# A change to a kernel

A Trainium2 kernel in raw Bass for eight cores. Each change is traced through the code before it is run; then its result is given, and at the end why.

## The inputs

From the reference program:

~~~python
kernel_name = 'mk_adaln_d2_jaxref_r8_92a024'
~~~

The reference program's inputs, by name, type and shape, before any split over the cores:

~~~text
L0_attn_x: float32 [2, 1024, 256]
L0_attn_W_DKV: float32 [256, 64]
L0_attn_b_DKV: float32 [64]
L0_attn_W_DQ: float32 [256, 64]
L0_attn_b_DQ: float32 [64]
L0_attn_W_UK: float32 [64, 256]
L0_attn_b_UK: float32 [256]
L0_attn_W_UV: float32 [64, 256]
L0_attn_b_UV: float32 [256]
L0_attn_W_UQ: float32 [64, 256]
L0_attn_b_UQ: float32 [256]
L0_attn_W_KR: float32 [256, 16]
L0_attn_b_KR: float32 [16]
L0_attn_W_QR: float32 [256, 16]
L0_attn_b_QR: float32 [16]
L0_attn_W_O: float32 [256, 256]
L0_attn_b_O: float32 [256]
L0_ffn_gate_w: float32 [32, 256]
L0_ffn_w_gate: float32 [32, 256, 96]
L0_ffn_w_up: float32 [32, 256, 96]
L0_ffn_w_down: float32 [32, 96, 256]
L0_c: float32 [2, 256]
L0_wmod: float32 [256, 1536]
L1_attn_wq: float32 [256, 256]
L1_attn_bq: float32 [256]
L1_attn_wk: float32 [256, 256]
L1_attn_bk: float32 [256]
L1_attn_wv: float32 [256, 256]
L1_attn_bv: float32 [256]
L1_attn_wo: float32 [256, 256]
L1_attn_bo: float32 [256]
L1_ffn_w_gate: float32 [256, 8]
L1_ffn_w_gate_up: float32 [8, 256, 256]
L1_ffn_w_down: float32 [8, 128, 256]
L1_ffn_w_sh_gate_up: float32 [256, 1024]
L1_ffn_w_sh_down: float32 [512, 256]
L1_c: float32 [2, 256]
L1_wmod: float32 [256, 1536]
~~~

## The kernel

This version passes the check below. Parts that the changes do not touch are left out, as marked.

~~~python
from contextlib import ExitStack
import numpy as np
import concourse.bass as bass
from concourse import mybir
F32 = mybir.dt.float32
I32 = mybir.dt.int32
F16 = mybir.dt.float16
BF16 = mybir.dt.bfloat16
ALU = mybir.AluOpType
ACT = mybir.ActivationFunctionType
AX = mybir.AxisListType
CORES = 8
P = 128
B, S, D = 2, 1024, 256
OWN = B * S // CORES
NT, NO = S // P, OWN // P
CH = 512
NC, CT = S // CH, CH // P
KT = D // P
H, DH = 16, 16
G, HG = 4, 4
LAT = 64
LK = LAT + DH + 1
QK = 2 * DH
E0, I0, TOP0 = 32, 96, 8
E1, I1, TOP1, ISH = 8, 128, 2, 512
NF0 = E0 * I0 // P
NF1 = (E1 * I1 + ISH) // P
NSH = ISH // P
WT = 3 * D
VH = DH + 1
VW = H * VH + 16
KVW = D + 2 * (P + 1)
EPS = 1e-5
ROOT_BITS = 0x5F3759DF - (1 << 22) - (1 << 31)
SHIFT_A, SCALE_A, SHIFT_B, SCALE_B = range(4)
HALVES = 2 * G
STEPS = HALVES * NT
UNITS = CT * HG
MAXIMA = HALVES * UNITS
ROW_AT = 6
AFTER = {15: [("project", 1, 1), ("project", 2, 0)], 18: [("project", 2, 1)],
         31: [("project", 3, 0), ("project", 3, 1)]}
AHEAD = 3
BKV_AT, WO_AT, ONES_AT = 7, 12, 9
FIRST, RATE = 7 * HG - 2, 11
PAIRS0, PAIRS1 = NF0 // 2, NF1 // 2 + 1
FREED = [(g + 1) * 2 * HG * S // (4 * WT) for g in range(G)]
def build(nc, a, out):
    with ExitStack() as ctx:
        def sb(name, shape, dt=F32):
            return ctx.enter_context(nc.sbuf_tensor(name, shape, dt))
        def sem(name):
            return ctx.enter_context(nc.semaphore(name))
        psum = ctx.enter_context(nc.psum_tensor("psum", [P, 8 * 512], F32))
        bank = [psum[:, i * 512:(i + 1) * 512] for i in range(8)]
        O_ST = 0
        O_SRCK = O_ST + 2 * G * HG * S * 2
        O_V = O_SRCK + G * 2 * S * 2
        O_CTX = O_V + NT * VW * 4
        O_UP = O_CTX + G * S * 4
        O_W1 = NF0 * 2 * WT * 2
        O_HT = max(O_UP + 2048, O_W1 + (NF1 + 2) * 2 * WT * 2)
        O_XH = O_HT + KT * S * 4
        O_ACT = O_XH + 2 * CT * D * 4
        ARENA = O_ACT + 3 * 2 * CH * 4
        arena = sb("arena", [P, ARENA // 4])
        def part(off, n, dt=F32):
            v = arena[:, off // 4:off // 4 + n * (4 if dt == F32 else 2) // 4]
            return v if dt == F32 else v.bitcast(dt)
        stacks = part(O_ST, G * 2 * HG * S, F16).rearrange("p (g o i t) -> p g o i t", g=G, o=2, i=HG)
        kst, qst = stacks[:, :, 0], stacks[:, :, 1]
        srck = part(O_SRCK, G * 2 * S, F16).rearrange("p (g h t) -> p g h t", g=G, h=2)
        srcq = part(O_CTX, G * 2 * S, F16).rearrange("p (g h t) -> p g h t", g=G, h=2)[:, :, ::-1]
        vals = part(O_V, NT * VW).rearrange("p (t n) -> p t n", t=NT)
        hT = part(O_HT, KT * S).rearrange("p (k t) -> p k t", k=KT)
        xh = part(O_XH, 2 * CT * D).rearrange("p (c t d) -> p c t d", c=2, t=CT)
        wmod = part(O_ST + 32768, 2 * KT * 6 * D).rearrange("p (l k n) -> p l k n", l=2, k=KT)
        scb = part(O_ST + 57344, KT * 2 * P).rearrange("p (k l n) -> p k l n", k=KT, l=2)
        ones = part(O_ST + 57344 + 4096, P)
        wopad = part(O_ACT + 8192, G * D).rearrange("p (g n) -> p g n", g=G)
        mod_rows = part(O_XH, CH)[0:3 * 32]
        mT = part(O_HT + 6144, CH, F16)[0:HG]
        RP = 3 * H
        selB = part(O_HT + 7168, G * P, BF16)[0:RP]
        W0 = part(0, NF0 * 2 * WT, F16).rearrange("p (j h n) -> p j h n", j=NF0, h=2)
        W1 = part(O_W1, (NF1 + 2) * 2 * WT, F16).rearrange("p (j h n) -> p j h n", j=NF1 + 2, h=2)
        O_L1 = CT * KVW * 4 + 64
        kv1 = part(0, CT * KVW).rearrange("p (t n) -> p t n", t=CT)
        wo1 = part(O_L1, KT * D).rearrange("p (k n) -> p k n", k=KT)
        wos1 = part(O_L1 + 2048, KT * D).rearrange("p (k n) -> p k n", k=KT)
        bo1 = part(O_L1 + 6144, D)
        tmpc = xh[:, 1, 0:KT, :]
        tmpa = part(O_L1 + 9216, CT * D)
        tmpb = part(O_L1 + 13312, CT * D)
        kvb = part(O_L1 + 17408, 2 * 136).rearrange("p (h n) -> p h n", h=2)
        assert O_L1 + 17408 + 2 * 136 * 4 <= O_W1
        W0_BELOW = -(-(O_L1 + 7168) // (2 * WT * 2))
        KV1_BELOW = -(-O_L1 // (2 * WT * 2))
        assert W0_BELOW <= WO_AT - AHEAD and KV1_BELOW <= ONES_AT - 2
        x = sb("x", [P, NT, D])
        shared = sb("shared", [P, 4096])
        lat = shared[0:LK, 0:2 * 2 * CH].rearrange("p (c s t) -> p c s t", c=2, s=2)
# ... lines 104 to 126 left out
        routing_d = nc.dram_tensor("routing_d", (E0, CH), F32).ap()
# ... lines 128 to 164 left out
        def o_tok(n, k):
            return tmpa[:, n * D + k * P:n * D + (k + 1) * P]
        KV_BANK = (4, 5, 2, 3)
        def kv_psum(t0, n):
            b = KV_BANK[t0]
            return psum[:, b * 512:(b + n) * 512].rearrange("p (t n) -> p t n", t=n)
        def kv_tile(n):
            return (kv1 if n // CT else kv0)[:, n % CT]
        def key_pair(k):
            return kv0[:, 2 * k:2 * k + 2, 0:D], hT[:, k, CH:2 * CH].rearrange("p (t d) -> p t d", t=2)
        def key_and_query(g, i, k):
            a16 = arena[i * QK:(i + 1) * QK, :].bitcast(F16)
            key = O_SRCK // 2 + (2 * g + (0, 1, 0)[k]) * S
            apart = O_CTX // 2 + (2 * g + (1, 1, 0)[k]) * S - key
            return a16[:, key:key + 2 * apart].rearrange("p (o n) -> p o n", o=2)[:, :, 0:S]
        def ctx_cols(g, lo, n):
            off = (O_CTX + g * 4 * S) // 4 + lo
            return arena[:, off:off + n]
# ... lines 183 to 196 left out
        ln_var, ln_sd, xh_ready, tr_done, hT_ready, h32_ready, hhi_ready, hlo_ready = (
            sem("ln_var"), sem("ln_sd"), sem("xh_ready"), sem("tr_done"), sem("hT_ready"),
            sem("h32_ready"), sem("hhi_ready"), sem("hlo_ready"))
        latps_ready, lat_ready, lat_hi, lat_lo, up_split, up_ready, hi_done, lowps_ready, lo_done, vps_ready, v_done, pool_init = (
            sem("latps_ready"), sem("lat_ready"), sem("lat_hi"), sem("lat_lo"), sem("up_split"), sem("up_ready"),
            sem("hi_done"), sem("lowps_ready"), sem("lo_done"), sem("vps_ready"), sem("v_done"), sem("pool_init"))
        stack_ld = [sem(f"stack_ld{g}") for g in range(G)]
        max_ready, max_free, m_ready, mps_ready, mT_ready, mrow_ld = (
# ... lines 205 to 223 left out
        def halves_before(n, c):
            return KT * (piece(n, c) - NC)
        PIECES = ((0, 0), (0, 1), (1, 0), (1, 1), (2, 0), (2, 1), (2, 2), (3, 0))
        def piece(n, c):
            return PIECES.index((n, c))
        def tiles(n, c):
            return CT if n < 2 or (n, c) == (2, 0) else NO
        def first_tile(n, c):
            return CT + NO * (c - 1) if n == 2 and c else CT * c
        def tiles_through(n, c):
            return sum(tiles(*at) for at in PIECES[:piece(n, c) + 1])
        def tr_bank(n, c, k):
            if n == 1:
                return 6 + k if c else 4 + k
            if n == 2:
                return 6 + k
            return 2 * c + k
        def tr_out(n, c, k):
            at = NO * P if (n, c) == (2, 2) else 0
            return bank[tr_bank(n, c, k)][:, at:at + tiles(n, c) * P]
        def score_slot(h, r, i):
            return h * 32 + r * HG + i + (h + 1) + (1 if r > ROW_AT and h < HALVES - 1 else 0)
        def row_slot(h):
            return 0 if h == 0 else (h - 1) * 32 + (ROW_AT + 1) * HG + h
        slots = []
        for m in range(MAXIMA):
            slots.append(("maximum", m))
            slots += AFTER.get(m, [])
        BEFORE = slots.index(("maximum", UNITS))
        SLOTS_FIRST = slots.index(("maximum", 2 * UNITS)) - BEFORE
        def slots_after(n, i):
            def taken(m):
                first = min(m, FIRST)
                return min(BEFORE + first * SLOTS_FIRST // FIRST + (m - first) * RATE // (5 * HG), len(slots))
            of_step = range(taken(n * HG), taken((n + 1) * HG))
            return {0: of_step[0:1], 3: of_step[1:2], HG: of_step[2:]}.get(i, ())
        def in_step(n):
            return any(slots_after(n, i) for i in range(HG + 1))
        def unit(u):
            kh, rest_ = divmod(u, UNITS // NC)
            return kh, rest_ // 2, rest_ % 2
        SIDE_A, SIDE_B = psum[:, 0:1024], psum[:, 1024:2048]
        def pair(e):
            return psum[:, (4 + 2 * (e % 2)) * 512:(6 + 2 * (e % 2)) * 512]
        LOADS = 3 * HG * 16
# ... lines 269 to 273 left out
        def _(sp):
# ... lines 275 to 278 left out
            sp.dma_start(wd[:, :, :], a["wd"]).then_inc(ld_wd, 16)
            for dst, src in ((b81[0:LK, :], a["b81"]), (pe81, a["pe81"])):
                sp.dma_start(dst, src).then_inc(ld_pe, 16)
            for dst, src in ((up32[0], a["wuq"]), (up32[1], a["wuk"]), (up32[2], a["wuv"])):
                sp.dma_start(dst, src).then_inc(ld_up, 16)
            sp.dma_start(wmod[:, 0, :, 2 * D:6 * D], a["wmod0"][:, :, 2 * D:6 * D]).then_inc(ld_mod[1], 16)
            sp.dma_start(wmod[:, 1], a["wmod1"]).then_inc(ld_mod[2], 16)
            for dst, src in ((bd[:, :], a["bd"]), (bd8[:, :], a["bd8"])):
                sp.dma_start(dst, src).then_inc(ld_const, 16)
            def load_stack(g, k):
                for i in range(HG):
                    sp.dma_start(stacks[k * QK:(k + 1) * QK, g, :, i, :],
                                 key_and_query(g, i, k)).then_inc(stack_ld[g], 16)
            def load_sums(c):
                sp.wait_ge(pv_copied, G * (c + 1))
                for g in range(G):
                    sp.dma_start(sums[32 * g:32 * (g + 1), c, :],
                                 ctx_cols(g, c * CH, CH)[DH:P:32, :]).then_inc(ld_sums[c], 16)
            def load_reciprocals(c):
                sp.wait_ge(rsum_ready, c + 1)
                for k in range(3):
                    sp.dma_start(rT[k * H:(k + 1) * H, c, :], sparts[:, c, k, :]).then_inc(ld_rT[c], 16)
            for g in range(G):
                sp.wait_ge(hi_done, 4 * (g + 1))
                if g == 2:
                    sp.wait_ge(gps_ready, 2)
# ... lines 305 to 307 left out
                load_stack(g, 0)
                sp.wait_ge(lo_done, 4 * (g + 1))
                load_stack(g, 1)
                load_stack(g, 2)
# ... lines 312 to 316 left out
            def load_max_row(h):
                q, g = divmod(h, G)
                sp.wait_ge(mT_ready, h + 1)
                sp.dma_start(qst[96:97, g, :, q * CH:(q + 1) * CH], mT).then_inc(mrow_ld, 16)
# ... lines 321 to 333 left out
            for j in range(NF0):
# ... lines 335 to 337 left out
                if j == WO_AT:
                    sp.wait_ge(moe[0]["down_done"], NF0 + W0_BELOW)
                    for dst, s_ in ((wo1[:, :, :], a["wo1"]), (bo1, a["bo1"])):
                        sp.dma_start(dst, s_).then_inc(ld_l1, 16)
                if j >= AHEAD:
                    sp.wait_ge(moe[0]["wgu_done"], NF0 + j - AHEAD + 1)
# ... lines 344 to 352 left out
        def _(pool):
            v = nc.gpsimd
            v.memset(vals[:, :, :], 1.0).then_inc(pool_init, 1)
            pool.wait_ge(ld_x[1], 16)
            for dst, src in ((gw0[:, :, :], a["gw0"]), (gw1[:, :, :], a["gw1"]), (bq[:, :], a["bq1"])):
                pool.dma_start(dst, src).then_inc(ld_gw, 16)
            pool.wait_ge(ld_up, 3 * 16)
            for k in range(3):
                v.tensor_copy(up16[k][:, 0, :], up32[k]).then_inc(up_split, 1)
                pool.wait_ge(up_split, 2 * k + 1)
                v.tensor_tensor(up16[k][:, 1, :], up32[k], up16[k][:, 0, :], ALU.subtract).then_inc(up_split, 1)
            pool.wait_ge(ld_ident, 16)
            v.tensor_scalar(minus16[:, :], ident[:, :], -1.0, None, ALU.mult)
# ... lines 366 to 381 left out
            for l in range(2):
                gl = gate[:, l].rearrange("p a d -> p (a d)")
                for k, ins in enumerate((lambda: ts(pos, gl, 0.0, None, ALU.is_ge),
                                         lambda: ts(up_, gl, 0.25, None, ALU.max),
                                         lambda: tt(up_, up_, pos, ALU.mult),
# ... lines 387 to 399 left out
            def load_pair(n):
                if n < 2:
                    pool.wait_ge(vps_ready, NT)
                    pool.wait_ge(lat_ready, 2 * NC)
                else:
                    pool.wait_ge(w_split, n - 1)
                src = a["w_moe0"][:, n, :] if n < PAIRS0 else a["w_moe1"][:, n - PAIRS0, :]
                pool.dma_start(stage[:, n % 2, :], src).then_inc(ld_stage[n % 2], 16)
            def split(n):
# ... lines 409 to 411 left out
                pool.wait_ge(ld_stage[n % 2], 16 * (n // 2 + 1))
                pieces = [(k, slice(o, o + D)) for k in range(2) for o in range(0, WT, D)]
                for k, o in pieces:
                    ins = v.tensor_copy(w_h[:, k, o], src[:, k, o])
                ins.then_inc(w_hi, 1)
                pool.wait_ge(w_hi, n + 1)
                for k, o in pieces:
                    ins = v.tensor_tensor(w_l[:, k, o], src[:, k, o], w_h[:, k, o], ALU.subtract)
                ins.then_inc(w_split, 1)
            pool.wait_ge(mrow_ld, 2 * 16)
# ... lines 422 to 435 left out
            v.tensor_tensor(gate[:, 0, 0, :], bo1, gate[:, 1, 0, :], ALU.mult).then_inc(pool_self, 1)
            pool.wait_ge(pool_self, 15)
            pool.wait_ge(xh_ready, 2 * NT + CT)
            for t in range(NO):
                v.tensor_tensor(x[:, t, :], x[:, t, :], gate[:, 0, 0, :], ALU.add).then_inc(xb_ready, 1)
        @block.scalar
        def _(act):
            act.dma_start(ident[:, :], a["ident"]).then_inc(ld_ident, 16)
            act.wait_ge(ld_c, 16)
            nc.scalar.activation(sc[:, :, :].rearrange("p k l -> p (k l)"), cT[:, :], ACT.Silu).then_inc(sc_ready, 1)
            def modulation(l, kind, k):
                return mod[:, l, 2 * kind + k:2 * kind + k + 1]
            def for_latents(c):
                for k in range(KT):
                    act.wait_ge(tr_done, KT * c + k + 1)
                    nc.scalar.activation(hT[:, k, c * CH:(c + 1) * CH], bank[tr_bank(0, c, k)], ACT.Identity,
                                         bias=modulation(0, SHIFT_A, k),
                                         scale=modulation(0, SCALE_A, k)).then_inc(hT_ready, 1)
            def high_halves(n, c, ks=range(KT)):
                l, kind = n // 2, (SCALE_A, SHIFT_A) if n % 2 == 0 else (SCALE_B, SHIFT_B)
                w, lo = tiles(n, c) * P, first_tile(n, c) * P
                for k in ks:
                    act.wait_ge(tr_done, KT * piece(n, c) + k + 1)
                    if k:
                        act.wait_ge(h32_ready, halves_before(n, c) + k)
                    nc.scalar.activation(hhi[:, k, lo:lo + w], tr_out(n, c, k), ACT.Identity,
                                         bias=modulation(l, kind[1], k),
                                         scale=modulation(l, kind[0], k)).then_inc(hhi_ready, 1)
            def norm_sd(n, c):
                t0 = first_tile(n, c)
                t1 = t0 + tiles(n, c)
                act.wait_ge(ln_var, piece(n, c) + 1)
                nc.scalar.activation(sd[:, t0:t1], mv[:, t0:t1, 1], ACT.Sqrt, bias=eps[:, :]).then_inc(ln_sd, 1)
            def lat_cast(c, s_):
                act.wait_ge(lat_ready, 2 * c + s_ + 1)
                nc.scalar.activation(lat16[:, c, s_, 0, :], lat[:, c, s_, :], ACT.Copy).then_inc(lat_hi, 1)
            norm_sd(0, 0)
            act.wait_ge(mod_ready, 1)
            for_latents(0)
            norm_sd(0, 1)
            lat_cast(0, 0)
            for_latents(1)
            nc.scalar.activation(red[:, 0, 0:1], eps[:, :], ACT.Exp)
            lat_cast(0, 1)
            lat_cast(1, 0)
            lat_cast(1, 1)
            def project_high(ps, g, c):
                for o, dst in enumerate((srcq, srck)):
                    act.wait_ge(up_ready, 2 * (2 * g + c) + o + 1)
                    nc.scalar.activation(dst[:, g, 0, c * CH:(c + 1) * CH], ps[:, o * CH:(o + 1) * CH],
                                         ACT.Copy).then_inc(hi_done, 1)
            def project_low(ps, g, c):
                for o, dst in enumerate((srcq, srck)):
                    act.wait_ge(lowps_ready, 2 * (2 * g + c) + o + 1)
                    nc.scalar.activation(dst[:, g, 1, c * CH:(c + 1) * CH], ps[:, o * CH:(o + 1) * CH],
                                         ACT.Copy).then_inc(lo_done, 1)
            def empty_slot(e):
                kind, *at = slots[e]
                if kind == "project":
                    project_high(pair(e), *at)
            def copy_values(ps, j):
                act.wait_ge(pool_init, 1)
                for t in range(CT):
                    act.wait_ge(vps_ready, CT * j + (2 if t < 2 else 4))
                    vt = vals[:, j * CT + t, 0:H * VH].rearrange("p (h e) -> p h e", h=H)
                    nc.scalar.activation(vt[:, :, 0:DH], ps[:, t * D:(t + 1) * D].rearrange("p (h e) -> p h e", h=H),
                                         ACT.Copy).then_inc(v_done, 1)
            def max_row(h):
                act.wait_ge(mps_ready, h + 1)
                if h:
                    act.wait_ge(mrow_ld, h * 16)
                else:
                    act.wait_ge(latps_ready, 2 * NC)
                nc.scalar.activation(mT, bank[row_slot(h) % 3][0:HG, 0:CH // 2].bitcast(F16),
                                     ACT.Copy).then_inc(mT_ready, 1)
                q, g = divmod(h, G)
                if h < 2:
                    act.wait_ge(mT_ready, h + 1)
                    act.dma_start(qst[96:97, g, :, q * CH:(q + 1) * CH], mT).then_inc(mrow_ld, 16)
            def copy_context(h):
                q, g = divmod(h, G)
                act.wait_ge(pv_done, (h + 1) * NT)
                act.wait_ge(stack_ld[g], LOADS)
                nc.scalar.activation(ctx_cols(g, q * CH, CH), bank[3], ACT.Copy).then_inc(pv_copied, 1)
            def router_exp(n, n_exp, nt):
                act.wait_ge(lgs_ready, n + 1)
                nc.scalar.activation(prob[:, 0:nt, 0:n_exp], prob[:, 0:nt, 0:n_exp], ACT.Exp).then_inc(e_ready, 1)
            def router_out(n, n_exp, lo, nt):
                act.wait_ge(wtr_done, n + 1)
                if n == 1:
                    act.wait_ge(moe[0]["wb_ready"], NF0)
                    nc.scalar.activation(wT, bank[7][0:E0, 0:CH], ACT.Copy).then_inc(wT_ready, 1)
                    return
                if n == 2:
                    act.wait_ge(st_routing, 16)
                nc.scalar.activation(w3T[0:3 * n_exp, lo:lo + nt * P],
                                     bank[7][0:3 * n_exp, 0:nt * P // 2].bitcast(BF16), ACT.Copy).then_inc(wT_ready, 1)
            project_high(SIDE_A, 0, 0)
            project_high(SIDE_B, 0, 1)
            project_low(SIDE_A, 0, 0)
            project_low(SIDE_B, 0, 1)
            copy_values(SIDE_A, 0)
            project_high(SIDE_B, 1, 0)
            copy_values(SIDE_A, 1)
            project_low(SIDE_B, 1, 0)
            act.wait_ge(modps_ready, 2)
            nc.scalar.activation(mod_rows, bank[2][0:3 * 32, :], ACT.Copy).then_inc(row_copied, 1)
            for l in range(2):
                act.wait_ge(gps_ready, l + 1)
                nc.scalar.activation(gate[:, l].rearrange("p a d -> p (a d)"), bank[(3, 1)[l]],
                                     ACT.Copy).then_inc(gate_raw, 1)
            max_row(0)
            for e in range(UNITS, BEFORE):
                empty_slot(e)
            act.wait_ge(lat_lo, 2 * NC)
            for n in range(STEPS):
                h, r = divmod(n, NT)
                if n >= 2:
                    act.wait_ge(pv_done, n - 1)
                for i in range(HG):
                    act.wait_ge(s_ready, n * HG + i + 1)
# ... lines 557 to 573 left out
            def key_exp(k):
                keys, place = key_pair(k)
                act.wait_ge(kv_done, 2 * (k + 1))
                nc.scalar.activation(place, keys, ACT.Exp).then_inc(ek_ready, 1)
            def query_features(k):
                act.wait_ge(qps_ready, 1)
                z = bank[7][:, k * OWN:(k + 1) * OWN]
                nc.scalar.activation(qT[:, k, :], z, ACT.Relu, bias=bq[:, k:k + 1])
                nc.scalar.activation(tmpc[:, k, :], z, ACT.Exp, bias=bq[:, k:k + 1]).then_inc(eq_ready, 1)
            def experts(l, nf, n_chunks, w):
                s = moe[l]
                def cast(tau):
                    act.wait_ge(s["wgu_done"], tau + 1)
                    if tau >= 4:
                        act.wait_ge(s["down_done"], tau - 3)
                    nc.scalar.activation(ahi[:, tau % 4, 0:w], wgu[:, tau % 2, 0:w],
                                         ACT.Copy).then_inc(s["hi_ready"], 1)
# ... lines 591 to 645 left out
        def _(pe):
            mm = nc.tensor.matmul
            def modulate(at, n):
                l, m = divmod(n, 8)
                for k in range(KT):
                    ins = mm(at, wmod[:, l, k, m * P:(m + 1) * P], sc[:, k, l:l + 1],
                             start=(k == 0), stop=(k == KT - 1))
                return ins
            def norm_tr(n, c):
                pe.wait_ge(xh_ready, tiles_through(n, c))
                for k in range(KT):
                    for t in range(tiles(n, c)):
                        m = first_tile(n, c) + t
                        ins = nc.tensor.transpose(tr_out(n, c, k)[:, t * P:(t + 1) * P],
                                                  xh[:, m // CT, m % CT, k * P:(k + 1) * P], ident[:, :])
                    ins.then_inc(tr_done, 1)
            def latent(c, s_):
                for k in range(KT):
                    ins = mm(bank[4 + 2 * c + s_][0:LK, :], wd[:, k, s_ * LK:(s_ + 1) * LK],
                             hT[:, k, c * CH:(c + 1) * CH], start=(k == 0), stop=(k == KT - 1))
                ins.then_inc(latps_ready, 1)
            PASSES = ((0, 0), (0, 1), (1, 0))
            def project_half(ps, g, c, s_):
                for o, (hs, hm) in enumerate(PASSES):
                    ins = mm(ps[:, s_ * CH:(s_ + 1) * CH], up16[s_][:, hs, g * P:(g + 1) * P],
                             lat16[:, c, s_, hm, :], start=(o == 0), stop=(o == 2))
                ins.then_inc(up_ready, 1)
            def project(ps, g, c):
                for s_ in range(2):
                    project_half(ps, g, c, s_)
            def project_less_high(ps, g, c):
                for s_, src in enumerate((srcq, srck)):
                    pe.wait_ge(hi_done, 2 * (2 * g + c) + s_ + 1)
                    mm(ps[:, s_ * CH:(s_ + 1) * CH], minus16[:, :], src[:, g, 0, c * CH:(c + 1) * CH], start=False,
                       stop=True, skip_group_check=True).then_inc(lowps_ready, 1)
            def project_values(ps, j, ts):
                for t in ts:
                    for o, (hs, hm) in enumerate(PASSES):
                        ins = mm(ps[:, t * D:(t + 1) * D], lat16[:, j, 1, hs, t * P:(t + 1) * P], up16[2][:, hm, :],
                                 start=(o == 0), stop=(o == 2))
                    ins.then_inc(vps_ready, 1)
            def modulate_rows(k):
                for n in range(3):
                    l, o = divmod(n + 1, 2)
                    ins = mm(bank[2][32 * n:32 * n + 32, :], scb[:, k, l, 0:32],
                             wmod[:, l, k, o * 2 * D:(o + 1) * 2 * D], start=(k == 0), stop=(k == KT - 1))
                if k == KT - 1:
                    ins.then_inc(modps_ready, 1)
            def modulate_gate(l, k):
                ins = mm(bank[(3, 1)[l]], scb[:, k, l, :], wmod[:, l, k, 4 * D:6 * D], start=(k == 0),
                         stop=(k == KT - 1))
                if k == KT - 1:
                    ins.then_inc(gps_ready, 1)
            def maximum(ps, m):
                h, u = divmod(m, UNITS)
                (q, g), (kh, t, j) = divmod(h, G), unit(u)
                if u % (UNITS // NC) == 0 and q == 0:
                    pe.wait_ge(hi_done, 4 * g + 2 * (kh + 1))
                for o in range(2):
                    rows = slice((2 * j + o) * QK, (2 * j + o + 1) * QK)
                    ins = mm(ps[:, o * CH:(o + 1) * CH], srcq[rows, g, 0, q * CH + t * P:q * CH + (t + 1) * P],
                             srck[rows, g, 0, kh * CH:(kh + 1) * CH], start=True, stop=True)
                ins.then_inc(max_ready, 1)
            def fill_slot(e):
                if e >= 2:
                    kind, *at = slots[e - 2]
                    if kind == "project":
                        pe.wait_ge(lo_done, 2 * (2 * at[0] + at[1] + 1))
                    else:
                        pe.wait_ge(max_free, at[0] + 1)
                kind, *at = slots[e]
                if kind == "project":
                    project(pair(e), *at)
                else:
                    maximum(pair(e), *at)
            def keep_clock(operand, b, n):
                for _ in range(n):
                    mm(bank[b], operand[:, 0:P], operand[:, 0:CH], start=True, stop=True)
            pe.wait_ge(zeros_ready, 1)
            keep_clock(hhi[:, 0, :], 7, 20)
            pe.wait_ge(sc_ready, 1)
            pe.wait_ge(ld_mod[0], 16)
            for m in range(4):
                ins = modulate(bank[6][:, m:m + 1], m)
            ins.then_inc(modps_ready, 1)
            pe.wait_ge(ld_ident, 16)
            norm_tr(0, 0)
            keep_clock(hhi[:, 0, :], 7, 6)
            pe.wait_ge(ld_wd, 16)
            pe.wait_ge(hT_ready, KT)
            latent(0, 0)
            norm_tr(0, 1)
            latent(0, 1)
            pe.wait_ge(hT_ready, KT * NC)
            for s_ in range(2):
                latent(1, s_)
            def free_slot(slot):
                if slot < 3:
                    return
                old = slot - 3
                rows = [h for h in range(HALVES) if row_slot(h) <= old]
                if row_slot(rows[-1]) == old:
                    pe.wait_ge(mT_ready, len(rows))
                else:
                    pe.wait_ge(exp_done, old + 1 - len(rows))
            def max_transposes(h):
                slot = row_slot(h)
                free_slot(slot)
                pe.wait_ge(m_ready, h + 1)
                for t in range(CT):
                    ins = nc.tensor.transpose(bank[slot % 3][0:HG, t * P // 2:(t + 1) * P // 2].bitcast(F16),
                                              m16[:, h % 2, t * HG:(t + 1) * HG], id16[:, :])
                ins.then_inc(mps_ready, 1)
            def score(h, r, i):
                q, g = divmod(h, G)
                slot = score_slot(h, r, i)
                free_slot(slot)
                if r == 0 and i == 0:
                    if q == 0:
                        pe.wait_ge(stack_ld[g], LOADS)
                    pe.wait_ge(mrow_ld, 16 * (h + 1))
                mm(bank[slot % 3], kst[0:97, g, i, r * P:(r + 1) * P], qst[0:97, g, i, q * CH:(q + 1) * CH],
                   start=True, stop=True).then_inc(s_ready, 1)
            def values(n):
                h, r = divmod(n, NT)
                g = h % G
                pe.wait_ge(exp_done, HG * (n + 1))
                if n == 0:
                    pe.wait_ge(v_done, NT)
                if r == 0 and h:
                    pe.wait_ge(pv_copied, h)
                for i in range(HG):
                    c = (g * HG + i) * VH
                    ins = mm(bank[3][32 * i:32 * i + 32, :], vals[:, r, c:c + 32], probs[:, r % 2, i, :],
                             start=(r == 0), stop=(r == NT - 1))
                ins.then_inc(pv_done, 1)
            def spread(c, g, b):
                mm(bank[b], selB[:, g * P:(g + 1) * P], rT[:, c, :], start=True, stop=True).then_inc(rb_ready, 1)
            def out_proj(n, b):
                for g in range(G):
                    ins = mm(bank[b][:, 0:D], ctx_cols(g, n * P, P), wos[:, g, :], start=(g == 0), stop=(g == G - 1))
                ins.then_inc(op_ready, 1)
            def logits(n, c, gw, n_exp, b, part=0, parts=1):
                pe.wait_ge(h32_ready, halves_before(n, c) + KT)
                per = tiles(n, c) // parts
                for t in range(part * per, (part + 1) * per):
                    m = first_tile(n, c) + t
                    for k in range(KT):
                        ins = mm(bank[b][:, t * n_exp:(t + 1) * n_exp], hT[:, k, m * P:(m + 1) * P], gw[:, k, :],
                                 start=(k == 0), stop=(k == KT - 1))
                if part == parts - 1:
                    ins.then_inc(lg_ready, 1)
            pe.wait_ge(up_split, 6)
            pe.wait_ge(lat_lo, 2)
            project(SIDE_A, 0, 0)
            pe.wait_ge(lat_lo, 2 * NC - 1)
            project_half(SIDE_B, 0, 1, 0)
            pe.wait_ge(lat_lo, 2 * NC)
            project_half(SIDE_B, 0, 1, 1)
            for m in range(UNITS):
                fill_slot(m)
                if m == 1:
                    pe.wait_ge(const_ready, 1)
                    project_less_high(SIDE_A, 0, 0)
                    project_less_high(SIDE_B, 0, 1)
                if m == 2:
                    pe.wait_ge(lo_done, 2)
                    project_values(SIDE_A, 0, (0, 1))
                if m == 3:
                    project_values(SIDE_A, 0, (2, 3))
                if m in (4, 5):
                    pe.wait_ge(lo_done, 4)
                    project_half(SIDE_B, 1, 0, m - 4)
                if m == 6:
# ... lines 820 to 823 left out
                if m == 8:
                    project_less_high(SIDE_B, 1, 0)
                if m in (9, 10):
                    if m == 9:
                        pe.wait_ge(lo_done, 6)
                        pe.wait_ge(scb_ready, 1)
                        pe.wait_ge(ld_mod[1], 16)
# ... lines 831 to 842 left out
            def router(n, n_exp, nt):
                pe.wait_ge(route_ready, n + 1)
                for t in range(nt):
                    if n == 1:
                        ins = nc.tensor.transpose(bank[7][0:n_exp, t * P:(t + 1) * P], prob[:, t, 0:n_exp], ident[:, :])
                        continue
                    ins = nc.tensor.transpose(bank[7][0:3 * n_exp, t * P // 2:(t + 1) * P // 2].bitcast(BF16),
                                              prob3[:, t, 0:3 * n_exp], idb16[:, :])
                ins.then_inc(wtr_done, 1)
# ... lines 852 to 892 left out
            def biases(b):
                mm(bank[b], ident[:, :], bkv[:, :], start=True, stop=False)
            def keys_values(n, b):
                for o, (k, wh, h) in enumerate(terms1):
                    ins = mm(bank[b], h[:, k, n * P:(n + 1) * P], W1[:, NF1 + k, wh, 0:2 * D],
                             start=(n < CT and o == 0), stop=(o == len(terms1) - 1))
                ins.then_inc(kvps_ready, 1)
            def queries(b):
                for m in range(KT):
                    for o, (k, wh, h) in enumerate(terms1):
                        ins = mm(bank[b][:, m * OWN:(m + 1) * OWN],
                                 W1[:, NF1 + k, wh, 2 * D + m * P:2 * D + (m + 1) * P],
                                 h[:, k, 0:OWN], start=(o == 0), stop=(o == len(terms1) - 1))
                ins.then_inc(qps_ready, 1)
            def keys_values_sum(n0, n1):
                for n in range(n0, n1):
                    for hh in range(2):
                        o = D + hh * (P + 1)
                        ins = mm(bank[hh][:, 0:P + 1], kv_tile(n)[:, hh * P:(hh + 1) * P], kv_tile(n)[:, o:o + P + 1],
                                 start=(n == 0), stop=(n == NT - 1))
                        if n == NT - 1:
                            ins.then_inc(kvb_ps, 1)
            def experts(l, W, nf, n_chunks, w):
                s = moe[l]
                ct = w // P
                def gate_up(c, j):
                    tau, e = c * nf + j, j % 2
                    if l == 1:
                        j = (j - NSH) % nf
                    cols = slice(c * w, (c + 1) * w)
                    if c == 0:
                        pe.wait_ge(w_split, j // 2 + 1 if l == 0 else PAIRS0 + PAIRS1)
                    for which in range(2):
# ... lines 926 to 935 left out
                        terms = [(k, wh, h) for k in range(KT) for wh, h in ((0, hhi), (0, hlo), (1, hhi))]
                        for n, (k, wh, h) in enumerate(terms):
                            o = which * D + k * P
                            ins = mm(bank[b][:, 0:w], W[:, j, wh, o:o + P], h[:, k, cols], start=(n == 0),
                                     stop=(n == len(terms) - 1))
                        ins.then_inc(s[("g_ready", "u_ready")[which]], 1)
# ... lines 942 to 996 left out
                def down(c, j):
# ... lines 998 to 1001 left out
                    jw = (j - NSH) % nf if l == 1 else j
                    for o, (act_h, wh) in enumerate(((ahi, 0), (ahi, 1), (alo, 0))):
                        for t in range(ct):
                            ins = mm(bank[t // 2][:, (t % 2) * D:(t % 2 + 1) * D],
# ... lines 1006 to 1039 left out
            for t in range(2, CT):
                keys_values(CT + t, KV_BANK[t])
            for done, (n0, n1) in enumerate(((CT, CT + 2), (CT + 2, CT + 3), (CT + 3, CT + 4))):
                pe.wait_ge(k_ready, 2 + done + 1)
                keys_values_sum(n0, n1)
# ... lines 1045 to 1065 left out
            keep_clock(W1[:, 0, 0, :], 2, 12)
            norm_tr(3, 0)
            pe.wait_ge(x_new, 2 * NT + NO)
            logits(3, 0, gw1, E1, 6)
            experts(1, W1, NF1, 1, OWN)
        @block.vector
        def _(dve):
            v = nc.vector
            own = [0]
            def step(ins):
                own[0] += 1
                ins.then_inc(dve_self, 1)
                dve.wait_ge(dve_self, own[0])
            v.memset(hhi[:, 0, :], 0.0).then_inc(zeros_ready, 1)
            step(v.memset(eps[:, :], EPS))
            def stats(n, c):
                t0 = first_tile(n, c)
                t1 = t0 + tiles(n, c)
                for t in range(t0, t1):
                    ins = v.bn_stats(st6[:, t, :], x[:, t, :])
                step(ins)
                for t in range(t0, t1):
                    ins = v.bn_aggr(mv[:, t, :], st6[:, t, :])
                ins.then_inc(ln_var, 1)
                if (n, c) == (1, 0):
                    dve.wait_ge(ln_var, piece(n, c) + 1)
            def inverse_root(cols):
                half, y, t = sd[:, cols], rs[:, cols], st6[:, cols, 0]
                step(v.tensor_scalar(half, mv[:, cols, 1], EPS, 0.5, ALU.add, ALU.mult))
                step(v.tensor_scalar(y.bitcast(I32), half.bitcast(I32), -0.5, float(ROOT_BITS), ALU.mult, ALU.add))
                for _ in range(3):
                    step(v.tensor_tensor(t, y, y, ALU.mult))
                    step(v.tensor_tensor(t, t, half, ALU.mult))
                    step(v.scalar_tensor_tensor(y, t, 1.5, y, ALU.subtract, ALU.mult))
            def xhat(n, c):
                t0 = first_tile(n, c)
                cols = slice(t0, t0 + tiles(n, c))
                if (n, c) == (1, 0):
                    inverse_root(cols)
                else:
                    dve.wait_ge(ln_sd, piece(n, c) + 1 - (1 if n else 0))
                    step(v.reciprocal(rs[:, cols], sd[:, cols]))
                for m in range(t0, t0 + tiles(n, c)):
                    v.tensor_scalar(xh[:, m // CT, m % CT, :], x[:, m, :], mv[:, m, 0:1], rs[:, m:m + 1], ALU.subtract,
                                    ALU.mult).then_inc(xh_ready, 1)
            def one_more(n0, n1):
                cols = mod[:, :, :].rearrange("p l m -> p (l m)")[:, 4 * n0:4 * n1]
                scale = cols.rearrange("p (n s k) -> p n s k", s=2, k=KT)[:, :, 1, :]
                v.tensor_scalar(scale, scale, 1.0, None, ALU.add).then_inc(mod_ready, 1)
            def latent(c, s_):
                dve.wait_ge(latps_ready, 2 * c + s_ + 1)
                v.scalar_tensor_tensor(lat[:, c, s_, :], bank[4 + 2 * c + s_][0:LK, :], b81[0:LK, s_:s_ + 1],
                                       pe81[:, c * CH:(c + 1) * CH], ALU.add, ALU.mult).then_inc(lat_ready, 1)
            def latent_low(c, s_):
                dve.wait_ge(lat_hi, 2 * c + s_ + 1)
                v.tensor_tensor(lat16[:, c, s_, 1, :], lat[:, c, s_, :], lat16[:, c, s_, 0, :],
                                ALU.subtract).then_inc(lat_lo, 1)
            def empty_slot(e):
                kind, *at = slots[e]
                ps = pair(e)
                if kind == "project":
                    g, c = at
                    cols = slice(c * CH, (c + 1) * CH)
                    for o, dst in enumerate((srcq, srck)):
                        dve.wait_ge(hi_done, 2 * (2 * g + c) + o + 1)
                        v.tensor_tensor(dst[:, g, 1, cols], ps[:, o * CH:(o + 1) * CH], dst[:, g, 0, cols],
                                        ALU.subtract).then_inc(lo_done, 1)
                elif kind == "maximum":
                    h, u = divmod(at[0], UNITS)
                    kh, t, j = unit(u)
                    dve.wait_ge(max_ready, at[0] + 1)
                    if u == 0 and h >= 2:
                        dve.wait_ge(mps_ready, h - 1)
                    v.tensor_reduce(mpart[:, h % 2, kh, t * HG + 2 * j:t * HG + 2 * j + 2],
                                    ps.rearrange("p (o s) -> p o s", o=2), AX.X, ALU.max).then_inc(max_free, 1)
                    if u == UNITS - 1:
                        dve.wait_ge(max_free, UNITS * (h + 1))
                        v.tensor_tensor(m16[:, h % 2, :], mpart[:, h % 2, 0, :], mpart[:, h % 2, 1, :],
                                        ALU.max).then_inc(m_ready, 1)
            def reciprocal_part(c, o):
                r, pt = sums[:, c, :], sparts[:, c]
                k, rest_of_k = divmod(o - 1, 2)
                if o == 0:
                    dve.wait_ge(ld_sums[c], 16 * G)
                    step(v.reciprocal(r, r))
                elif rest_of_k:
                    step(v.tensor_tensor(r, r, pt[:, k, :], ALU.subtract))
                elif k < 2:
                    step(v.tensor_copy(pt[:, k, :], r))
                else:
                    v.tensor_copy(pt[:, k, :], r).then_inc(rsum_ready, 1)
            dve.wait_ge(ld_x[0], 16)
            stats(0, 0)
            xhat(0, 0)
            dve.wait_ge(modps_ready, 1)
            step(v.tensor_copy(mod[:, 0, 0:4], bank[6][:, 0:4]))
            one_more(0, 1)
            dve.wait_ge(ld_x[1], 16)
            stats(0, 1)
            xhat(0, 1)
            dve.wait_ge(ld_pe, 2 * 16)
            for s_ in range(2):
                latent(0, s_)
                latent_low(0, s_)
            for s_ in range(2):
                latent(1, s_)
            for s_ in range(2):
                latent_low(1, s_)
            for e in range(len(slots)):
                empty_slot(e)
                if slots[e][0] == "maximum" and RECIP_AT <= slots[e][1] < RECIP_AT + 6:
                    reciprocal_part(0, slots[e][1] - RECIP_AT)
                if slots[e] == ("maximum", UNITS - 1):
                    dve.wait_ge(ld_modcols, 3 * 16)
                    one_more(1, 4)
            def normalise(c, g, b):
                dve.wait_ge(rb_ready, c * G + g + 1)
                z = ctx_cols(g, c * CH, CH)
                v.tensor_tensor(z, bank[b], z, ALU.mult).then_inc(norm_done, 1)
            def residual(n, b):
                dve.wait_ge(op_ready, n + 1)
                v.tensor_tensor(x[:, n, :], bank[b][:, 0:D], x[:, n, :], ALU.add).then_inc(x_new, 1)
            def modulated(n, c):
                l, kind = n // 2, (SCALE_A, SHIFT_A) if n % 2 == 0 else (SCALE_B, SHIFT_B)
                w, lo = tiles(n, c) * P, first_tile(n, c) * P
                for o, k in enumerate((1, 0)):
                    dve.wait_ge(tr_done, KT * piece(n, c) + k + 1)
                    if o:
                        dve.wait_ge(hhi_ready, halves_before(n, c) + o)
                    scale, shift = (mod[:, l, 2 * i + k:2 * i + k + 1] for i in kind)
                    v.tensor_scalar(hT[:, k, lo:lo + w], tr_out(n, c, k), scale, shift, ALU.mult,
                                    ALU.add).then_inc(h32_ready, 1)
            def low_halves(n, c):
                lo = first_tile(n, c) * P
                cols = slice(lo, lo + tiles(n, c) * P)
                dve.wait_ge(h32_ready, halves_before(n, c) + KT)
                for k in range(KT):
                    dve.wait_ge(hhi_ready, halves_before(n, c) + k + 1)
                    v.tensor_tensor(hlo[:, k, cols], hT[:, k, cols], hhi[:, k, cols],
                                    ALU.subtract).then_inc(hlo_ready, 1)
            def over(row, n_exp, nt):
                return red[:, row, 0:nt].unsqueeze(2).to_broadcast([P, nt, n_exp])
            def router_logits(n, n_exp, nt, b):
                lg = bank[b][:, 0:nt * n_exp].rearrange("p (t e) -> p t e", t=nt)
                dve.wait_ge(lg_ready, n + 1)
                step(v.tensor_reduce(red[:, 0, 0:nt], lg, AX.X, ALU.max))
                v.tensor_tensor(prob[:, 0:nt, 0:n_exp], lg, over(0, n_exp, nt), ALU.subtract).then_inc(lgs_ready, 1)
            def router_largest(n, n_exp, top_k, nt):
                pr, rst = prob[:, 0:nt, 0:n_exp], rest[:, 0:nt, 0:n_exp]
# ... lines 1215 to 1229 left out
                step(ins)
                step(v.tensor_tensor(pr, pr, rst, ALU.subtract))
            def router_weights(n, n_exp, nt):
                pr = prob[:, 0:nt, 0:n_exp]
# ... lines 1234 to 1242 left out
                for k in range(3):
# ... lines 1244 to 1247 left out
                    else:
                        step(ins)
                        step(v.tensor_tensor(pr, pr, part3, ALU.subtract))
            def keys_values(n, b):
                dve.wait_ge(ld_bkv, 16)
                dve.wait_ge(kvps_ready, n + 1)
                v.tensor_tensor(kv_tile(n)[:, 0:D], bank[b][:, 0:D], bkv[:, 0:D], ALU.add)
                dst = kv_tile(n)[:, D:KVW].rearrange("p (h e) -> p h e", h=2)[:, :, 0:P]
                v.tensor_tensor(dst, bank[b][:, D:2 * D].rearrange("p (h e) -> p h e", h=2),
                                bkv[:, D:2 * D].rearrange("p (h e) -> p h e", h=2), ALU.add).then_inc(kv_done, 1)
            def key_features(k):
                keys, place = key_pair(k)
                dve.wait_ge(ek_ready, k + 1)
                step(v.tensor_scalar(place, place, 1.0, None, ALU.min))
                v.scalar_tensor_tensor(keys, keys, 0.0, place, ALU.max, ALU.add).then_inc(k_ready, 1)
            def query_features(k):
                dve.wait_ge(eq_ready, k + 1)
                v.scalar_tensor_tensor(qT[:, k, :], tmpc[:, k, :], 1.0, qT[:, k, :], ALU.min,
                                       ALU.add).then_inc(q_ready, 1)
            def experts(l, nf, n_chunks, w):
                s = moe[l]
                ct = w // P
                def low(tau):
                    dve.wait_ge(s["hi_ready"], tau + 1)
                    v.tensor_tensor(alo[:, tau % 4, 0:w], wgu[:, tau % 2, 0:w], ahi[:, tau % 4, 0:w],
                                    ALU.subtract).then_inc(s["a_ready"], 1)
                def add_experts(c, through, left, count):
                    dve.wait_ge(s[left], count)
                    dve.wait_ge(s["down_done"], (c + 1) * nf)
                    def gated(k):
                        g2 = gate[:, l, 1, :].unsqueeze(1).to_broadcast([P, 2, D])
                        v.tensor_tensor(through[:, k, :].rearrange("p (t d) -> p t d", t=2),
                                        bank[k].rearrange("p (t d) -> p t d", t=2), g2,
                                        ALU.mult).then_inc(s["y_read"], 1)
                    def added(k):
                        xc = x[:, c * ct + 2 * k:c * ct + 2 * k + 2, :]
                        v.tensor_tensor(xc, through[:, k, :].rearrange("p (t d) -> p t d", t=2), xc,
                                        ALU.add).then_inc(x_new, 2)
# ... lines 1286 to 1347 left out
                for tau in range(n_chunks * nf):
# ... lines 1349 to 1360 left out
                    if tau:
                        low(tau - 1)
                    if l == 1 and tau == 1:
                        router_largest(2, E1, TOP1, NO)
# ... lines 1365 to 1376 left out
                    if l == 0:
# ... lines 1378 to 1381 left out
                        if c:
                            next_layer(j)
                low(n_chunks * nf - 1)
                add_experts(n_chunks - 1, wgu, "a_ready", n_chunks * nf)
            for g in range(G):
# ... lines 1387 to 1402 left out
            low_halves(2, 2)
            for done, (t, n) in enumerate(((0, 2), (2, 1), (3, 1))):
                place = tmpb[:, t * D:(t + n) * D].rearrange("p (t d) -> p t d", t=n)
                dve.wait_ge(ek_ready, 2 + done + 1)
# ... lines 1407 to 1417 left out
            for n in range(NO):
                dve.wait_ge(num_ready, n + 1)
                ps = bank[6 + n].rearrange("p (h e) -> p h e", h=2)
                step(v.tensor_scalar(red[:, 0, :].rearrange("p (h e) -> p h e", h=2), ps[:, :, P:P + 8], 1e-8,
                                     None, ALU.add))
                step(v.reciprocal(red[:, 1, :], red[:, 0, :]))
                for hh in range(2):
                    r8 = red[:, 1, hh * 8:(hh + 1) * 8].unsqueeze(2).to_broadcast([P, 8, DH])
                    ins = v.tensor_tensor(o_tok(n, hh).rearrange("p (h e) -> p h e", h=8),
                                          ps[:, hh, 0:P].rearrange("p (h e) -> p h e", h=8), r8, ALU.mult)
                ins.then_inc(o_ready, 1)
            dve.wait_ge(xb_ready, NO)
# ... lines 1430 to 1443 left out
def constants():
    h_of = np.arange(P) // DH
    head = np.tile(np.arange(H), 3)
# ... lines 1447 to 1462 left out
def rotary():
    rope = np.arange(S, dtype=np.float32)[:, None] * np.exp(
        np.arange(0, DH, 2, dtype=np.float32) * np.float32(-np.log(10000.0) / DH))
    pe81 = np.ones((LK, S), np.float32)
    pe81[LAT:LAT + DH:2] = np.sin(rope).T
    pe81[LAT + 1:LAT + DH:2] = np.cos(rope).T
    return pe81
def ktiles(w):
    return w.reshape(-1, P, w.shape[1]).transpose(1, 0, 2)
# ... lines 1472 to 1484 left out
    def up(w, b):
        u = np.zeros((LK, H, QK), np.float32)
        u[0:LAT, :, 0:DH] = w.reshape(LAT, H, DH)
        u[LAT:LAT + DH, :, DH:] = np.eye(DH, dtype=np.float32)[:, None, :]
        u[LK - 1, :, 0:DH] = b.reshape(H, DH)
        return u.reshape(LK, H * QK)
# ... lines 1491 to 1498 left out
    def moe(g, u, dn):
        n = g.shape[1] // P
        w = np.empty((P, n, WT), np.float32)
        w[:, :, 0:D] = g.reshape(KT, P, n, P).transpose(1, 2, 0, 3).reshape(P, n, D)
        w[:, :, D:2 * D] = u.reshape(KT, P, n, P).transpose(1, 2, 0, 3).reshape(P, n, D)
        w[:, :, 2 * D:] = dn.reshape(n, P, D).transpose(1, 0, 2)
        return w.reshape(P, n // 2, 2 * WT)
# ... lines 1506 to 1519 left out
def layout_core(f, core):
    b, own = divmod(core, CORES // B)
    d = {
        "x": np.roll(f["L0_attn_x"][b], -own * OWN, 0),
        "pe81": np.roll(rotary(), -own * OWN, 1),
        "cT": ktiles(np.stack([f["L0_c"][b], f["L1_c"][b]], 1)).reshape(P, KT * 2),
    }
    return {k: np.ascontiguousarray(v) for k, v in d.items()}
def kernel(**inputs):
# ... lines 1529 to 1534 left out
    aps = {k: nc.dram_tensor(f"in_{k}", v.shape, F32, kind="ExternalInput").ap() for k, v in cores[0].items()}
    out = nc.dram_tensor("out", (OWN, D), F32, kind="ExternalOutput").ap()
# ... lines 1537 to 1541 left out
~~~

## The check

Each version is built for the chip and then run in the instruction-level simulator with its race detector on. The run must end, and the outputs must be finite and agree with the reference within bounds. A version can fail by a data race, a semaphore race, a deadlock, NaN or inf, wrong values, a read of memory that it has not written, or a refusal by the build. The simulator fills memory that was never written with NaN and refuses most reads of bytes that still belong to an earlier tile.

## Change 1, to the kernel above

~~~diff
--- before.py
+++ after.py
@@ -39,8 +39,8 @@
 UNITS = CT * HG
 MAXIMA = HALVES * UNITS
 ROW_AT = 6
-AFTER = {15: [("project", 1, 1), ("project", 2, 0)], 18: [("project", 2, 1)],
-         31: [("project", 3, 0), ("project", 3, 1)]}
+AFTER = {15: [("project", 1, 1), ("project", 2, 0)], 35: [("project", 2, 1)],
+         51: [("project", 3, 0)], 60: [("project", 3, 1)]}
 AHEAD = 3
 BKV_AT, WO_AT, ONES_AT = 7, 12, 9
 FIRST, RATE = 7 * HG - 2, 11
~~~

### Trace

1. The diff has one hunk, the `AFTER` table. `("project", 1, 1)` and `("project", 2, 0)` stay after maximum 15. `("project", 2, 1)` moves from after maximum 18 to after 35. `("project", 3, 0)` moves from after 31 to after 51, and `("project", 3, 1)` from after 31 to after 60. Affected are the list `slots`, `SLOTS_FIRST`, `slots_after`, the PSUM pairs chosen by `e % 2` (banks 4-5 and 6-7), the semaphores `up_ready`, `hi_done`, `lo_done`, `max_ready` and `max_free`, and the time at which `srcq`/`srck` of g = 2 and 3 are filled.

2. Constants. `UNITS = CT * HG` = 4 * 4 = 16 and `MAXIMA` = 8 * 16 = 128. The new list has indices 0-15 for maxima 0-15, 16-17 for the two projections, 18-37 for maxima 16-35, 38 for project (2,1), 39-54 for maxima 36-51, 55 for project (3,0), 56-64 for maxima 52-60, and 65 for project (3,1). The total stays 128 + 5 = 133. `BEFORE` is still 18. Maximum 32 now sits at index 34, so `SLOTS_FIRST` falls from 19 to 16.

3. Does the list still drain fully? For m = 256, `taken` gives 18 + 16 + 230 * 11 // 20 = 160, capped at 133. All slots are taken, so this closes.

4. Does the PSUM pair alternation survive? `fill_slot(e)` looks at `slots[e - 2]` and waits on `lo_done` for a projection, or on `max_free` for a maximum. For e = 40 the predecessor is project (2,1), giving `lo_done` >= 2 * (2 * 2 + 1 + 1) = 12. Projections before it are (0,0), (0,1), (1,0), (1,1), (2,0) at two increments each, so (2,1) brings the count to 12. Their order is unchanged, and the pair reuse closes.

5. Is each projection issued before a maximum needs it? In `maximum`: `if u % (UNITS // NC) == 0 and q == 0: pe.wait_ge(hi_done, 4 * g + 2 * (kh + 1))`. `UNITS // NC` = 8.
   - m = 16: g = 1, kh = 0, needs 6; (1,0) is projected in the first UNITS loop. m = 24 needs 8; (1,1) is at index 16. Closed.
   - m = 32: g = 2, kh = 0, needs 10; (2,0) at index 17. Closed.
   - m = 40: kh = 1, needs 12; (2,1) at index 38, while m = 40 is at index 43. Closed.
   - m = 48: h = 3, q = 0, g = 3, u = 0, kh = 0, needs 4 * 3 + 2 = 14. Its index is 39 + 12 = 51. Project (3,0) is at index 55, four slots later.
   - m = 56: kh = 1, needs 16; its index is 60, and project (3,1) is at 65.

6. Can `hi_done` reach 14 without project (3,0)? The printed increments are in `project_high`, `act.wait_ge(up_ready, 2 * (2 * g + c) + o + 1)` followed by `.then_inc(hi_done, 1)`. For (3,0) it waits for `up_ready` >= 13. Through (2,1) there are six projections, 12 `up_ready` increments, hence `hi_done` = 12. The 13th comes from `project_half` in slot 55, issued by the tensor queue itself. That queue stands at slot 51 in `pe.wait_ge(hi_done, 14)`, and a wait in its own instruction stream cannot be passed by the later projection. The cycle is: PE waits for ACT, ACT waits for `up_ready` 13, and that increment lies behind the PE wait. It holds on every schedule.

7. When is slot 51 reached? `taken(56)` = 34 + 30 * 11 // 20 = 50 and `taken(60)` = 34 + 34 * 11 // 20 = 52, so step n = 14 issues slots 50 and 51, slot 51 at i = 3. The main-loop lines on PE are left out, but any place that issues slots in index order meets slot 51 before 55.

8. Can another stall come sooner? Maximum 31 is at index 33. `taken(24)` = 18 + 24 * 16 // 26 = 32, so it moves into step 6; formerly it was at index 34 with `taken(24)` = 35, inside step 5. `max_transposes(1)` waits for `m_ready` >= 2, which needs maximum 31. Similarly maximum 47, index 50, moves from step 13 to step 14, beside the row at `ROW_AT` = 6 of h = 1. The lines placing `max_transposes` are left out, so whether a row is requested ahead of its maxima is not settled. If it is, the result is again a stall of the same kind.

9. Does the delay expose a race first? The stack loads wait: `sp.wait_ge(hi_done, 4 * (g + 1))` and `sp.wait_ge(lo_done, 4 * (g + 1))`. The score waits on `stack_ld[g]` for `LOADS`. Late projections therefore delay these loads rather than unorder them. DVE keeps the same slot order with `hi_done` and `max_ready` waits. Nothing printed becomes unordered before slot 51, and operand shapes are unchanged.

10. Weighing: the certain fault is the PE wait for `hi_done` >= 14 at maximum 48, ahead of the projection that permits it; the wait for 16 at maximum 56 repeats the fault. The possible early row stall of step 8 has the same class. The forecast is a deadlock during the attention steps, at the latest in step 14.

Verdict before the run: it deadlocks (chance of passing: 2 in 100).

### Result

The version deadlocked.

~~~text
DeadlockException: Deadlock detected!
simulate(): machine quiescent with 25 timeline(s) still parked — deadlock:
  Core 0: PE waits for ACT, ACT waits for PE.
  Core 0: PE is stuck at I-2309 (Matmult, kernel.py:706): hi_done (Sem150) is 12 and must be >= 14. ACT I-885 (Activation, kernel.py:485) would add 1, but comes 12 instructions after I-864, where ACT is stuck; 3 more instructions would add to it.
  Core 0: ACT is stuck at I-864 (EventSemaphore, just before kernel.py:509): mps_ready (Sem163) is 2 and must be >= 3. PE I-2321 (Matmult, kernel.py:756) would add 1, but comes 10 instructions after I-2309, where PE is stuck; 5 more instructions would add to it.
  Core 0: DVE is stuck at I-5354 (EventSemaphore, just before kernel.py:1139): max_ready (Sem160) is 48 and must be >= 49. PE I-2310 (Matmult, kernel.py:706) would add 1, but comes 1 instruction after I-2309, where PE is stuck; 79 more i
~~~

## Trying a fix

Step 6 found this fault: PE holds at maximum 48 for `hi_done` >= 14 with 12 counted, and project (3,0) is behind it. A repair must put that projection ahead without starving maximum 47, which row 2 needs: two more slots would put it at index 52, while `taken(60)` is 52 with `SLOTS_FIRST` 16. The message's DVE line is cut.

~~~diff
--- before.py
+++ after.py
@@ -41,5 +41,5 @@
 ROW_AT = 6
 AFTER = {15: [("project", 1, 1), ("project", 2, 0)], 35: [("project", 2, 1)],
-         51: [("project", 3, 0)], 60: [("project", 3, 1)]}
+         42: [("project", 3, 0)], 44: [("project", 3, 1)]}
 AHEAD = 3
 BKV_AT, WO_AT, ONES_AT = 7, 12, 9
@@ -251,5 +251,5 @@
             slots += AFTER.get(m, [])
         BEFORE = slots.index(("maximum", UNITS))
-        SLOTS_FIRST = slots.index(("maximum", 2 * UNITS)) - BEFORE
+        SLOTS_FIRST = len(slots) - MAXIMA + 2 * UNITS - BEFORE
         def slots_after(n, i):
             def taken(m):
~~~

Projects (3,0) and (3,1) get indices 46 and 49, steps 11 and 12, before maximum 48 at 53 and maximum 56 at 61. `SLOTS_FIRST` returns to 19, so maximum 47 at 52 falls in step 13. The last stack load can also begin before h = 2 needs its row. The main risk is the left-out order of projections, rows and context copies on ACT; both projections avoid the likely copy around step 9. A pass is likely. Chance of passing: 82 in 100.

The patched version passed the check.

The run confirms the two hunks together; neither was tested alone, and the patched version was not run on a chip. The patch cures the fault by order and changes no wait statement. It gives up the late places after maxima 51 and 60 and the smaller `SLOTS_FIRST`, but keeps the projections spread out. Keeping (3,0) and (3,1) after maximum 31 would also put them ahead of maximum 48, but only with (2,1) moved ahead of them again: `up_ready`, `hi_done` and `lo_done` are awaited by counts that assume the order (2,1), (3,0), (3,1). With (2,1) back after maximum 18, that form is the table before change 1, which passed the check. The context copy "around step 9" is a guess at left-out lines.

## Why change 1 failed

The deciding rule comes from the code: on an in-order queue, a count must not be awaited before the same queue issues what leads to it. Before the change the table protected the wait in `maximum`, because every projection of a group stood ahead of the first maximum that reads it. The Trainium skill's debugging page lists unsatisfiable semaphore waits as a cause of kernel hangs, so a chip would hang too (not run).

The trace in hindsight. Step 5 decided it, with step 6. Step 6 is false in one part, where it gives the cycle as "ACT waits for `up_ready` 13, and that increment lies behind the PE wait". ACT was parked earlier, at I-864, on `mps_ready` >= 3; its `hi_done` copy I-885 lies 12 instructions after I-864. The `up_ready` block is real but was not the wait reached. Step 8's open doubt is settled for the failing version: `mps_ready` is 2, so the row of h = 1 passed, and the transposes for the third row follow the blocked matmul, so no earlier row stall came. Steps 7 and 8 leaned on left-out main-loop lines; `max_ready` at 48 confirms that slot 51 was the one reached. The patched version passed with both projections ahead of maximum 48.

To carry over. When a slot table moves a producer on an in-order queue, compute for each wait on that same queue the count it needs, and check that every producer needed for that count has a smaller slot index, including at the first consumer of each group. A wait on another queue needs no such index order, only that no cycle of waits arises. Recount the pace too where it is derived from the same table.
